# A change to a kernel

A Trainium2 kernel in Tile for eight cores. Each change is traced through the code before it is run; then its result is given, and at the end why.

## The inputs

The reference program's inputs, by name, type and shape, before any split over the cores:

~~~text
x: bfloat16 [2, 256, 56, 56]
L0_conv_w_g: bfloat16 [8, 16, 256]
L0_conv_b_g: bfloat16 [8, 16]
L0_conv_w_theta: bfloat16 [8, 16, 256]
L0_conv_b_theta: bfloat16 [8, 16]
L0_conv_w_phi: bfloat16 [8, 16, 256]
L0_conv_b_phi: bfloat16 [8, 16]
L0_conv_w_out: bfloat16 [256, 128]
L0_conv_b_out: bfloat16 [256]
L0_conv_gamma: bfloat16 [256]
L0_conv_beta: bfloat16 [256]
L0_conv_running_mean: bfloat16 [256]
L0_conv_running_var: bfloat16 [256]
L1_attn_W_attn: bfloat16 [256, 768]
L1_attn_W_proj: bfloat16 [256, 256]
L1_ffn_gate_w: bfloat16 [256, 8]
L1_ffn_gate_b: bfloat16 [8]
L1_ffn_W1: bfloat16 [8, 256, 512]
L1_ffn_b1: bfloat16 [8, 512]
L1_ffn_W2: bfloat16 [8, 512, 256]
L1_ffn_b2: bfloat16 [8, 256]
~~~

## The kernel

This version passes the check below. Parts that the changes do not touch are left out, as marked.

~~~python
from contextlib import ExitStack
import concourse.bass as bass
from concourse import mybir, masks
BF = mybir.dt.bfloat16
F32 = mybir.dt.float32
I32 = mybir.dt.int32
F16 = mybir.dt.float16
U16 = mybir.dt.uint16
U32 = mybir.dt.uint32
ACT = mybir.ActivationFunctionType
ALU = mybir.AluOpType
AX = mybir.AxisListType
R8 = [list(range(8))]
N = 3136
NC = 1568
NR = 196
NT = 392
QB = 392
NE = 8
C = 198
GR = ((0, 6), (6, 8))
def input_shard_spec():
    return {}
def kernel(tc, ins, outs):
    nc = tc.nc
    out = outs[0]
    with ExitStack() as es:
        cst = es.enter_context(tc.sbuf_pool(name="cst", bufs=1))
        wk = es.enter_context(tc.sbuf_pool(name="wk", bufs=2))
# ... lines 30 to 32 left out
        def misc(shape, dt=F32):
            turn[0] ^= 1
            return pA.tile(shape, dt, name="m", tag="a%d" % turn[0])
        def wide():
            return pS.tile([128, 2, 512], F32, name="S", tag="S")
        ident = cst.tile([128, 128], BF, name="ident")
        masks.make_identity(nc, ident[:])
        warm = cst.tile([128, 512], BF, name="warm")
        nc.vector.memset(warm[:], 0.0)
        ones = cst.tile([128, 128], BF, name="ones")
        nc.vector.memset(ones[:], 1.0 / 256)
        one = cst.tile([98, 128], BF, name="one")
        nc.vector.memset(one[:], 1.0)
        e5 = cst.tile([128, 1], F32, name="e5")
        nc.vector.memset(e5[:], 1e-5)
        rows = cst.tile([44, 128], BF, name="rows")
        nc.vector.memset(rows[:], 0.0)
        nat = {}
        for nm in ("phi", "g", "theta"):
            nat[nm] = cst.tile([128, 257], BF, name="n_" + nm)
        brow = cst.tile([98, 256], BF, name="brow")
        x_sb = cst.tile([128, 2, 2, NT], BF, name="x_sb")
# ... lines 55 to 68 left out
        wout = cst.tile([128, 2, 128], BF, name="wout")
# ... lines 70 to 75 left out
        wat = cst.tile([128, 2, 768], BF, name="wat")
        nc.sync.dma_start(out=wat[:], in_=ins["L1_attn_W_attn"].rearrange("(k p) n -> p k n", p=128))
        wpr = cst.tile([64, 4, 256], BF, name="wpr")
        nc.sync.dma_start(out=wpr[:], in_=ins["L1_attn_W_proj"].rearrange("(h d) n -> d h n", d=64))
        gw = cst.tile([128, 2, 8], BF, name="gw")
        gb = cst.tile([98, 8], BF, name="gb")
        b2 = cst.tile([8, 256], BF, name="b2")
        nc.sync.dma_start(out=b2[:], in_=ins["L1_ffn_b2"][:, :])
        W1 = cst.tile([128, NE, 2, 512], BF, name="W1")
        W2 = cst.tile([128, NE, 4, 256], BF, name="W2")
        bd = cst.tile([128, 128], BF, name="bd")
# ... lines 87 to 92 left out
        Va = cst.tile([128, 25, 128], BF, name="Va")
        nc.gpsimd.memset(Va[:, :, 64:128], 1.0)
        def iota(shape, pattern, base=0, mul=0):
            t = wk.tile(shape, I32, name="io", tag="yb")
            nc.gpsimd.iota(t[:], pattern=pattern, base=base, channel_multiplier=mul)
            return t
        i16 = cst.tile([98, 16], F16, name="i16")
        nc.gpsimd.tensor_copy(i16[:], iota([98, 16], [[1, 16]], base=1)[:])
        i13 = cst.tile([98, 13], F16, name="i13")
        nc.gpsimd.tensor_copy(i13[:], iota([98, 13], [[1, 13]])[:])
        tok = cst.tile([98, 4], F16, name="tok")
        nc.gpsimd.tensor_copy(tok[:], iota([98, 4], [[-98, 4]], base=NT - 1, mul=-1)[:])
        spread = cst.tile([16, 8, 16], F16, name="spread")
        nc.vector.tensor_single_scalar(spread[:], iota([16, 8, 16], [[0, 8], [-1, 16]], mul=1)[:], 0.0, op=ALU.is_equal)
        sel = cst.tile([98, 4, 128], F16, name="sel")
# ... lines 108 to 110 left out
        tcol = cst.tile([98, 4, 25], F16, name="tcol")
# ... lines 112 to 114 left out
        base = cst.tile([98, 8], F32, name="base")
        for e0, e1 in GR:
            nc.gpsimd.tensor_copy(base[:, e0:e1], iota([98, e1 - e0], [[C, e1 - e0]])[:])
        one16 = cst.tile([98, 98], F16, name="one16")
        nc.gpsimd.memset(one16[:], 1.0)
        upper = cst.tile([98, 98], F16, name="upper")
# ... lines 121 to 123 left out
        tie = cst.tile([98, 8], F32, name="tie")
# ... lines 125 to 129 left out
        WT = cst.tile([128, 2, 256], BF, name="WT")
# ... lines 131 to 135 left out
        Mc = cst.tile([128, 2, 16], F32, name="Mc")
        pg = cst.tile([98, 2, 2, 2, 256], BF, name="pg")
# ... lines 138 to 146 left out
        for b in range(2):
# ... lines 148 to 151 left out
            mm = wk.tile([128, 128], F32, name="mm")
            nc.vector.tensor_mul(mm[:], pm[:], bd[:])
            nc.vector.reduce_sum(Mc[:, b], mm[:].rearrange("p (g d) -> p d g", d=16), axis=AX.X)
        Mall = cst.tile([128, 8, 32], F32, name="Mall")
        with tc.collective(replica_groups=R8, shared_outs=[Mall[:]], sems=1) as cc:
            inc = cc.remote_dma_broadcast_einops(Mall[:], Mc[:].rearrange("p b d -> p (b d)"), remote_sem=cc.sems[0],
                                                 repeat="R p f -> S p R f")
            cc.wait_inc(cc.sems[0], inc, acquire=[Mall[:]])
        pt = misc([128, 44], BF)
        nc.tensor.transpose(pt[:], rows[:], ident[0:44, 0:44])
        cols = cst.tile([128, 44], F32, name="cols")
# ... lines 163 to 166 left out
        inv = cst.tile([128, 2], F32, name="inv")
# ... lines 168 to 170 left out
        cb = cst.tile([128, 2], F32, name="cb")
# ... lines 172 to 174 left out
        woT = cst.tile([128, 256], BF, name="woT")
# ... lines 176 to 180 left out
        wac = cst.tile([128, 2, 768], BF, name="wac")
        cen = cst.tile([128, 2, 128], BF, name="cen")
# ... lines 183 to 193 left out
        Ms = cst.tile([128, 32], F32, name="Ms")
        nc.vector.reduce_sum(Ms[:], Mall[:].rearrange("p r f -> p f r"), axis=AX.X)
        AT, bz, T1 = [], [], []
        for b in range(2):
            Mbd = wk.tile([128, 8, 16], BF, name="Mbd")
# ... lines 199 to 203 left out
            T1.append(wk.tile([128, 257], BF, name="T1"))
            (nc.scalar.copy, nc.vector.tensor_copy)[b](T1[b][:], p1[:])
        for b in range(2):
            p2 = wide()
            at = wk.tile([128, 2, 256], BF, name="AT", bufs=3)
# ... lines 209 to 215 left out
            bb = wk.tile([128, 2], F32, name="bz")
# ... lines 217 to 219 left out
        z = cst.tile([128, 2, 2, NT], BF, name="z")
        qk = cst.tile([128, 2, 8, NR], BF, name="qk")
        vT = cst.tile([64, 2, 8, NR], BF, name="vT")
        kq = cst.tile([128, N], BF, name="kq")
        qkf = qk[:].rearrange("p c r t -> p (c r t)")
        vTf = vT[:].rearrange("p c r t -> p (c r t)")
        def moments(src):
            sq = wk.tile([128, 2, NT], BF, name="sq")
            nc.vector.tensor_mul(sq[:], src, src)
            return sq
        def head(c):
# ... lines 231 to 249 left out
            m2 = wk.tile([128, NT], F32, name="m2", bufs=1)
            nc.scalar.activation(m2[:], pm[:], ACT.Square)
            va = wk.tile([128, NT], F32, name="va", bufs=1)
# ... lines 253 to 256 left out
            rs = wk.tile([128, NT], (BF, F32)[c], name="rs%d" % c, bufs=1)
            nc.scalar.activation(rs[:], va[:], ACT.Exp, scale=-0.5)
            yield
            qk_o = wk.tile([128, 8, NR], BF, name="qk_o")
            v_o = wk.tile([64, 8, NR], BF, name="v_o")
# ... lines 262 to 264 left out
            if c == 0:
                raw = wk.tile([128, 4, NT], BF, name="raw", tag="y_o")
                raw2 = wk.tile([128, 2, NT], BF, name="raw2", tag="y_o")
# ... lines 268 to 296 left out
            with tc.collective(replica_groups=R8, shared_outs=[qk[:, c], vT[:, c]], sems=2) as cc:
                inc1 = cc.remote_dma_broadcast_einops(qk[:, c], qk_o[:], remote_sem=cc.sems[0],
                                                      rearrange="R p S f -> S p R f")
                inc2 = cc.remote_dma_broadcast_einops(vT[:, c], v_o[:], remote_sem=cc.sems[1],
                                                      rearrange="R p S f -> S p R f")
                cc.wait_inc(cc.sems[0], inc1, acquire=[qk[:, c]])
                cc.wait_inc(cc.sems[1], inc2, acquire=[vT[:, c]])
        def prep_kq(c):
            for i in range(4):
                sl = slice(NC * c + QB * i, NC * c + QB * i + QB)
                nc.vector.tensor_copy(kq[0:64, sl], qkf[64:128, sl])
                nc.vector.tensor_copy(kq[64:128, sl], qkf[0:64, sl])
        def prep_v(c):
            js = range(0, 13) if c == 0 else range(12, 25)
            end = NC * (c + 1)
            for j0 in range(js[0], js[-1] + 1, 8):
                nj = min(8, js[-1] + 1 - j0)
                pv = misc([128, 8, 64], BF)
                for j in range(j0, j0 + nj):
                    w = min(128, end - 128 * j)
                    nc.tensor.transpose(pv[0:w, j - j0, :], vTf[:, 128 * j:128 * j + w], ident[0:64, 0:64])
                full = nj if 128 * (j0 + nj) <= end else nj - 1
                nc.vector.tensor_copy(Va[:, j0:j0 + full, 0:64], pv[:, 0:full])
                if full < nj:
                    nc.vector.tensor_copy(Va[0:w, j, 0:64], pv[0:w, full])
                yield
        den = {}
        pend = []
        LAG = 3
        def flush(n):
            while len(pend) > n:
                pend.pop(0)()
        worst = cst.tile([128, 6], F32, name="worst")
        nc.gpsimd.memset(worst[:, 4:6], 0.0)
        def row_max(i):
            mrow = wk.tile([1, QB], BF, name="mrow")
            for t in range(4):
                mx = wk.tile([98, 8], F32, name="mx")
                for kb in range(i + 1):
# ... lines 336 to 340 left out
                    else:
                        sd = wk.tile([98, QB], F32, name="d")
# ... lines 343 to 346 left out
                m1 = wk.tile([98, 1], F32, name="m1")
                nc.vector.reduce_max(m1[:], mx[:, 0:i + 1], axis=AX.X)
                m2 = wk.tile([98, 1], BF, name="mneg")
# ... lines 350 to 354 left out
        def attend(i, y_o, hook=None, when=(), mrow=None):
# ... lines 356 to 360 left out
            def group(grp):
                S = wide()
                P = wk.tile([128, 2, QB], BF, name="P", bufs=5)
                lo = [max(0, 128 * j - q0) for j in grp]
                ws = [128 if j < nk - 1 else 32 * (1 + i // 4) for j in grp]
                for u, j in enumerate(grp):
                    side = u if mrow is None else 0
                    a, b = (qkf, kq) if side else (kq, qkf)
                    hs = slice(64 * side, 64 * side + 64)
                    nc.tensor.matmul(S[0:ws[u], u, lo[u]:QB], lhsT=a[hs, 128 * j:128 * j + ws[u]],
                                     rhs=b[hs, q0 + lo[u]:q0 + QB], start=True, stop=(mrow is None))
                    if mrow is not None:
                        nc.tensor.matmul(S[0:ws[u], u, lo[u]:QB], lhsT=one[0:1, 0:ws[u]], rhs=mrow[0:1, lo[u]:QB],
                                         start=False, stop=True)
                if max(lo) == 0 and min(ws) == 128:
                    nc.scalar.activation(P[:, 0:len(grp)], S[:, 0:len(grp), 0:QB], ACT.Exp, scale=0.125)
                else:
                    for u, j in enumerate(grp):
                        nc.scalar.activation(P[0:ws[u], u, lo[u]:], S[0:ws[u], u, lo[u]:QB], ACT.Exp, scale=0.125)
                for u, j in enumerate(grp):
                    w, c0, d1 = ws[u], lo[u], min(QB, 128 * j + 127 - q0)
                    if d1 > c0:
                        nc.gpsimd.affine_select(out=P[0:w, u, c0:d1], in_=P[0:w, u, c0:d1], pattern=[[1, d1 - c0]],
                                                base=q0 + c0 - 128 * j, channel_multiplier=-1,
                                                compare_op=ALU.is_ge, fill=0.0)
                def products():
                    if st["acc"] is None:
                        st["acc"] = [pA.tile([128, QB], F32, name="a", tag="a%d" % u) for u in range(2)]
                    acc = st["acc"]
                    for u, j in enumerate(grp):
                        w, c0 = ws[u], lo[u]
                        nc.tensor.matmul(acc[0][:, c0:], lhsT=Va[0:min(w, 64), j, :], rhs=P[0:min(w, 64), u, c0:],
                                         start=(st["cA"] == 0), stop=(st["cA"] == nk - 1), skip_group_check=True)
                        st["cA"] += 1
                        if w == 128:
                            nc.tensor.matmul(acc[1][:, c0:], lhsT=Va[64:128, j, :], rhs=P[64:128, u, c0:],
                                             start=(st["cB"] == 0), stop=(st["cB"] == nk - 2), skip_group_check=True)
                            st["cB"] += 1
                return products
            def finish():
                acc = st["acc"]
                u = i % 2
                tmp = wk.tile([128, QB], F32, name="tmp", bufs=4)
                nc.vector.tensor_copy(tmp[:], acc[0][:])
                if u == 0:
                    den["den"] = wk.tile([128, QB], F32, name="den")
                    den["num"] = []
                nc.vector.tensor_add(tmp[:], tmp[:], acc[1][:])
                nc.gpsimd.tensor_copy(den["den"][64 * u:64 * u + 64], tmp[64:128])
                den["num"].append(tmp)
                if u == 1:
                    den["rc"] = rc = wk.tile([128, QB], F32, name="rc")
                    den["last"] = normalise(dict(den))
            def normalise(den):
                rc = den["rc"]
                for v in range(4):
                    cs = slice(98 * v, 98 * v + 98)
                    nc.vector.reciprocal(rc[:, cs], den["den"][:, cs])
                    yield
                nc.vector.tensor_tensor_reduce(out=den["den"][:], in0=den["den"][:], in1=rc[:], scale=1.0, scalar=0.0, op0=ALU.add,
                                               op1=ALU.max, accum_out=worst[:, i // 2:i // 2 + 1])
                for v in range(2):
                    r = 2 * ((i - 1 + v) % 4)
                    eng = nc.vector if i == 7 or v == 1 else nc.gpsimd
                    eng.tensor_mul(y_o[:, r:r + 2, :], den["num"][v][0:64].rearrange("p (s t) -> p s t", s=2),
                                   rc[64 * v:64 * v + 64].rearrange("p (s t) -> p s t", s=2))
            for g0 in range(0, nk, 2):
                pv = group(order[g0:g0 + 2])
                last = g0 + 2 >= nk
                def run(pv=pv, last=last):
                    pv()
                    if last:
                        finish()
                pend.append(run)
                flush(LAG)
                for _ in range(when.count(g0 // 2) if when else 0):
                    next(hook, None)
        y = cst.tile([64, 2, 8, NR], BF, name="y")
        def send_y(c, y_o):
            with tc.collective(replica_groups=R8, shared_outs=[y[:, c]], sems=1) as cc:
                inc = cc.remote_dma_broadcast_einops(y[:, c], y_o[:], remote_sem=cc.sems[0],
                                                     rearrange="R p S f -> S p R f")
                cc.wait_inc(cc.sems[0], inc, acquire=[y[:, c]])
        t2 = cst.tile([128, 2, 2, NT], BF, name="t2")
        xn = cst.tile([128, 2, NT, 2], BF, name="xn")
        cwT = cst.tile([8, 2, NT], BF, name="cwT")
        cwd = [nc.dram_tensor("cwd%d" % c, [8, NT], BF) for c in range(2)]
        cwb, wb, ixi, ixo = [None] * 2, [None] * 2, [None] * 2, [None] * 2
        wgd = [nc.dram_tensor("wgd%d" % c, [4, NT], BF) for c in range(2)]
        b2T = cst.tile([128, 2, 8], F32, name="b2T")
        gwc = cst.tile([128, 2, 17], BF, name="gwc")
        def gate_weights():
            nc.vector.tensor_copy(gwc[:, :, 16], ones[:, 0:2])
            nc.vector.tensor_add(tie[:], tie[:], gb[:])
# ... lines 455 to 464 left out
        def rsqrt(v, shape):
            yv = wk.tile(shape, F32, name="nw")
            t = wk.tile(shape, F32, name="nt")
            nc.vector.tensor_single_scalar(yv[:].bitcast(I32), v[:].bitcast(I32), 1, op=ALU.arith_shift_right)
            nc.vector.tensor_scalar(out=yv[:].bitcast(I32), in0=yv[:].bitcast(I32), scalar1=-1.0, scalar2=float(0x5f3759df),
                                    op0=ALU.mult, op1=ALU.add)
            for _ in range(2):
                nc.vector.tensor_mul(t[:], yv[:], yv[:])
                nc.vector.scalar_tensor_tensor(out=t[:], in0=t[:], scalar=-0.5, in1=v[:], op0=ALU.mult, op1=ALU.mult)
                nc.vector.scalar_tensor_tensor(out=yv[:], in0=t[:], scalar=1.5, in1=yv[:], op0=ALU.add, op1=ALU.mult)
            return yv
        def post(c, dense=False):
            for o in range(2):
                pz = misc([128, NT])
                for h in range(4):
                    nc.tensor.matmul(pz[:].rearrange("p (b t) -> p b t", b=2), lhsT=wpr[:, h, 128 * o:128 * o + 128],
                                     rhs=y[:, c, h:h + 5:4, :], start=(h == 0), stop=(h == 3))
                nc.vector.tensor_add(t2[:, c, o], pz[:], z[:, c, o])
                if o == 0:
                    yield
            sq = moments(t2[:, c])
            yield
            pl = misc([98, 4, 18])
            for t in range(4):
                ts = slice(98 * t, 98 * t + 98)
# ... lines 490 to 493 left out
            st = wk.tile([98, 4, 18], F32, name="st")
            nc.vector.tensor_copy(st[:], pl[:])
            va = wk.tile([98, 4], F32, name="var")
# ... lines 497 to 501 left out
            dg = wk.tile([98, 4, 98], BF, name="dg")
            nc.vector.tensor_mul(dg[:], ident[0:98, 0:98].unsqueeze(1).to_broadcast([98, 4, 98]),
                                 rs[:].unsqueeze(2).to_broadcast([98, 4, 98]))
            lx = wk.tile([98, 4, 9], F32, name="lg")
            lg = lx[:, :, 0:8]
            nc.vector.tensor_add(lg, st[:, :, 0:8], st[:, :, 8:16])
            nc.vector.tensor_mul(lg, lg, rs[:].unsqueeze(2).to_broadcast([98, 4, 8]))
            nc.vector.tensor_add(lg, lg, tie[:].unsqueeze(1).to_broadcast([98, 4, 8]))
            m8 = wk.tile([98, 4, 8], F32, name="m8")
            for t in range(4):
                nc.vector.max(m8[:, t], lx[:, t, 0:8])
            mask = wk.tile([98, 4, 8], F16, name="mask")
            nc.vector.tensor_tensor(out=mask[:], in0=lg, in1=m8[:, :, 1:2].to_broadcast([98, 4, 8]), op=ALU.is_ge)
            pp = misc([98, 4, 8])
            nc.tensor.matmul(pp[:], lhsT=upper[:], rhs=mask[:], start=True, stop=False, skip_group_check=True)
            for t in range(3):
                nc.tensor.matmul(pp[:, t + 1:4], lhsT=one16[:], rhs=mask[:, t].unsqueeze(1).to_broadcast([98, 3 - t, 8]),
                                 start=False, stop=(t == 2), skip_group_check=True)
            pi = wk.tile([98, 4, 8], I32, name="pi")
            nc.vector.tensor_copy(pi[:], pp[:])
            hs = wk.tile([98, 2, 4, 8], F32, name="hs")
            nc.vector.tensor_tensor(out=hs[:, 0], in0=lg, in1=m8[:, :, 0:1].to_broadcast([98, 4, 8]), op=ALU.is_ge)
            nc.vector.tensor_sub(hs[:, 1], mask[:], hs[:, 0])
            nc.vector.tensor_copy(lx[:, :, 8:9], m8[:, :, 1:2])
            nc.vector.tensor_sub(lx[:], lx[:], m8[:, :, 0:1].to_broadcast([98, 4, 9]))
            ex = wk.tile([98, 4, 9], F32, name="ex")
            if c == 0:
                nc.scalar.activation(ex[:], lx[:], ACT.Exp)
            else:
                th = wk.tile([98, 4, 9], F32, name="th")
                nc.scalar.activation(th[:], lx[:], ACT.Tanh, scale=0.5)
            yield
            if not dense:
                normalised(c, dg)
                yield
                yield from route(c, pi, mask, hs)
            if c == 1:
                nc.vector.tensor_scalar(out=ex[:], in0=th[:], scalar1=-1.0, scalar2=1.0, op0=ALU.mult, op1=ALU.add)
                nc.vector.reciprocal(ex[:], ex[:])
                nc.vector.scalar_tensor_tensor(out=ex[:], in0=th[:], scalar=1.0, in1=ex[:], op0=ALU.add, op1=ALU.mult)
            sm = wk.tile([98, 4], F32, name="sm")
            nc.vector.reduce_sum(sm[:], ex[:, :, 0:8], axis=AX.X)
            if dense:
                nc.vector.reciprocal(sm[:], sm[:])
                nc.vector.tensor_mul(ex[:, :, 0:8], ex[:, :, 0:8], mask[:])
                cw = wk.tile([98, 4, 8], BF, name="cw")
                nc.vector.tensor_mul(cw[:], ex[:, :, 0:8], sm[:].unsqueeze(2).to_broadcast([98, 4, 8]))
                pt = misc([8, 4, 98], BF)
                for t in range(4):
                    nc.tensor.transpose(pt[:, t], cw[:, t], ident[0:98, 0:98])
                nc.vector.tensor_copy(cwT[:, c], pt[:].rearrange("p t n -> p (t n)"))
                nc.sync.dma_start(out=cwd[c][:, :], in_=cwT[:, c])
                cwb[c] = wk.tile([128, 8, C, 2], BF, name="yb")[:].rearrange("p e t k -> p (e t k)")[:, 0:8 * NT]
# ... lines 555 to 558 left out
            wv = wk.tile([98, 2, 4], F32, name="wv")
            nc.vector.reciprocal(wv[:, 0], sm[:])
            nc.vector.tensor_mul(wv[:, 1], ex[:, :, 8], wv[:, 0])
            late = wk.tile([98, 2, 4], F32, name="late")
            nc.vector.reduce_sum(late[:], hs[:, :, :, GR[1][0]:8], axis=AX.X)
            wg = wk.tile([98, 4, 2, 2], BF, name="wg")
# ... lines 565 to 567 left out
            yield
            pt = misc([4, 4, 98], BF)
            for t in range(4):
                nc.tensor.transpose(pt[:, t], wg[:, t].rearrange("p g k -> p (g k)"), ident[0:98, 0:98])
            wT = wk.tile([4, NT], BF, name="wT", tag="mrow")
            nc.vector.tensor_copy(wT[:], pt[:].rearrange("p t n -> p (t n)"))
            nc.sync.dma_start(out=wgd[c][:, :], in_=wT[:])
            wb[c] = wk.tile([128, 4, NT], BF, name="wb", tag="qk_o")
            nc.sync.dma_start(out=wb[c][:].rearrange("p l t -> p (l t)"),
                              in_=wgd[c][:, :].rearrange("l t -> (l t)").unsqueeze(0).to_broadcast([128, 4 * NT]))
            yield
        def normalised(c, dg):
            pmu, prs = misc([128, NT]), misc([128, NT])
            for k in range(2):
                nc.tensor.matmul(pmu[:], lhsT=ones[:], rhs=t2[:, c, k], start=(k == 0), stop=(k == 1))
            for t in range(4):
                nc.tensor.matmul(prs[:, 98 * t:98 * t + 98], lhsT=one[:], rhs=dg[:, t], start=True, stop=True)
            for k in range(2):
                d = wk.tile([128, NT], F32, name="d")
                nc.vector.tensor_sub(d[:], t2[:, c, k], pmu[:])
                nc.vector.tensor_mul(xn[:, c, :, k], d[:], prs[:])
        def route(c, pi, mask, hs):
            lo = wk.tile([98, 4, 8], I32, name="lo")
            nc.vector.tensor_single_scalar(lo[:], pi[:], 15, op=ALU.bitwise_and)
            l1 = wk.tile([98, 4, 8], F16, name="l1")
            nc.vector.scalar_tensor_tensor(out=l1[:], in0=lo[:], scalar=1.0, in1=mask[:], op0=ALU.add, op1=ALU.mult)
            oa = wk.tile([98, 4, 8, 16], F16, name="oa", tag="m2", bufs=1)
            nc.vector.tensor_tensor(out=oa[:], in0=l1[:].unsqueeze(3).to_broadcast([98, 4, 8, 16]),
                                    in1=i16[:].unsqueeze(1).unsqueeze(1).to_broadcast([98, 4, 8, 16]), op=ALU.is_equal)
            nc.vector.tensor_single_scalar(lo[:], pi[:], 4, op=ALU.arith_shift_right)
            hi = wk.tile([98, 4, 8], F16, name="hi")
            nc.vector.tensor_copy(hi[:], lo[:])
            ob = wk.tile([98, 4, 8, 13], F16, name="ob", tag="va", bufs=1)
            nc.vector.tensor_tensor(out=ob[:], in0=hi[:].unsqueeze(3).to_broadcast([98, 4, 8, 13]),
                                    in1=i13[:].unsqueeze(1).unsqueeze(1).to_broadcast([98, 4, 8, 13]), op=ALU.is_equal)
            nc.vector.tensor_mul(ob[:].rearrange("p t e j -> p t (e j)"), ob[:].rearrange("p t e j -> p t (e j)"),
                                 tok[:].unsqueeze(2).to_broadcast([98, 4, 104]))
            yield
            p16 = misc([16, 8, 13])
            for e in range(NE):
                for t in range(4):
                    nc.tensor.matmul(p16[:, e], lhsT=oa[:, t, e], rhs=ob[:, t, e], start=(t == 0), stop=(t == 3))
            x16 = wk.tile([16, 8, 13], F16, name="x16")
            nc.vector.tensor_copy(x16[:], p16[:])
            px = misc([128, 8, 13])
            nc.tensor.matmul(px[:], lhsT=spread[:].rearrange("p g j -> p (g j)"), rhs=x16[:], start=True, stop=True)
            ixi[c] = wk.tile([128, 8, 13], U16, name="ixi")
            nc.vector.tensor_scalar(out=ixi[c][:], in0=px[:], scalar1=-1.0, scalar2=NT - 1.0, op0=ALU.mult, op1=ALU.add)
            sl = wk.tile([98, 4, 8], F32, name="sl")
            nc.vector.scalar_tensor_tensor(out=sl[:], in0=pi[:], scalar=C - 1.0, in1=base[:].unsqueeze(1).to_broadcast([98, 4, 8]),
                                           op0=ALU.min, op1=ALU.add)
            over = wk.tile([98, 4, 8], F32, name="over")
            nc.vector.tensor_mul(over[:], pi[:], mask[:])
            nc.vector.reduce_max(worst[0:98, 4 + c:5 + c], over[:].rearrange("p t e -> p (t e)"), axis=AX.X)
            nc.vector.tensor_scalar(out=worst[0:98, 4 + c:5 + c], in0=worst[0:98, 4 + c:5 + c], scalar1=C - 0.5, scalar2=1e30,
                                    op0=ALU.is_gt, op1=ALU.mult)
            sh = wk.tile([98, 2, 4, 8], F32, name="sh")
            nc.vector.tensor_mul(sh[:], hs[:], sl[:].unsqueeze(1).to_broadcast([98, 2, 4, 8]))
            sg = wk.tile([98, 4, 2, 2], F16, name="sg")
            with nc.allow_low_precision("whole numbers up to 1583"):
                for g, (e0, e1) in enumerate(GR):
                    nc.vector.reduce_sum(sg[:, :, g].rearrange("p t k -> p k t"), sh[:, :, :, e0:e1], axis=AX.X)
            oc = wk.tile([98, 4, 4, 25], F16, name="oc", tag="rs1", bufs=1)
            nc.vector.tensor_mul(oc[:], tcol[:].unsqueeze(2).to_broadcast([98, 4, 4, 25]),
                                 sg[:].rearrange("p t g k -> p t (g k)").unsqueeze(3).to_broadcast([98, 4, 4, 25]))
            yield
            po = misc([128, 4, 25])
            for t in range(4):
                nc.tensor.matmul(po[:], lhsT=sel[:, t], rhs=oc[:, t],
                                 start=(t == 0), stop=(t == 3))
            ixo[c] = wk.tile([128, 4, 25], U16, name="ixo")
            nc.vector.tensor_copy(ixo[c][:], po[:])
            yield
        allr = [cst.tile([128, 2, 2, 8, NR], BF, name="allr%d" % c) for c in range(2)]
        ov = out.rearrange("b (k p) h w -> p b k (h w)", p=128)
        def experts(c, o0, n, hook=None, when=()):
            sl = slice(o0, o0 + n)
            acc = [pA.tile([128, NT], F32, name="a", tag="a%d" % o) for o in range(2)]
            for o in range(2):
                nc.tensor.matmul(acc[o][:, 0:n], lhsT=b2[:, 128 * o:128 * o + 128], rhs=cwT[:, c, sl], start=True, stop=False)
            def second(e, c2, hh):
                last = e == NE - 1 and c2 == 1
                for u, o in (((0, 0), (1, 0), (0, 1), (1, 1)) if last else ((0, 0), (0, 1), (1, 0), (1, 1))):
                    nc.tensor.matmul(acc[o][:, 0:n], lhsT=W2[:, e, 2 * c2 + u, 128 * o:128 * o + 128], rhs=hh[:, u, 0:n],
                                     start=False, stop=(last and u == 1))
            prev = []
            for e in range(NE):
                for c2 in range(2):
# ... lines 656 to 661 left out
                    hh = wk.tile([128, 4, C], BF, name="hh", bufs=3)[:].rearrange("p q t -> p (q t)")[:, 0:2 * NT].rearrange("p (u t) -> p u t", u=2)
# ... lines 663 to 669 left out
                    for _ in range(when.count(2 * e + c2) if when else 0):
                        next(hook, None)
            for p in prev:
                second(*p)
            snd = x_sb[:, c]
            for o in range(2):
                nc.vector.tensor_add(snd[:, o, 0:n], acc[o][:, 0:n], t2[:, c, o, sl])
            emit(c, snd)
        def emit(c, snd):
            bs = range(2)
            with tc.collective(replica_groups=R8, shared_outs=[allr[c][:, b] for b in bs], sems=2 * len(bs)) as cc:
                incs = []
                for i, b in enumerate(bs):
                    for k in range(2):
                        incs.append(cc.remote_dma_broadcast_einops(
                            allr[c][:, b, k], snd[:, k, NR * i:NR * i + NR], remote_sem=cc.sems[2 * i + k],
                            repeat="R p f -> S p R f"))
                for i, b in enumerate(bs):
                    for k in range(2):
                        cc.wait_inc(cc.sems[2 * i + k], incs[2 * i + k], acquire=[allr[c][:, b, k]])
            for b in bs:
                for k in range(2):
                    nc.sync.dma_start(out=ov[:, b, k, NC * c:NC * c + NC], in_=allr[c][:, b, k].rearrange("p r t -> p (r t)"))
        def words(ap):
            return ap.bitcast(U32)
        xgs = {}
        def fetch(c, e):
            xg = wk.tile([128, C, 2], BF, name="xg", tag="AT", bufs=3)
            nc.gpsimd.indirect_copy(words(xg[:].rearrange("p t k -> p (t k)")), words(xn[:, c].rearrange("p t k -> p (t k)")),
                                    ixi[c][:, e], i_know_this_is_slow=True)
            xgs[c, e] = xg
        def sparse(c, hook=None, when=()):
            yb = wk.tile([128, 8, C, 2], BF, name="yb")
            snd = x_sb[:, c]
            def back(g):
                e0, e1 = GR[g]
                for k in range(2):
                    yg = wk.tile([128, 396, 2], BF, name="yg", tag="P", bufs=5)
                    nc.gpsimd.indirect_copy(words(yg[:].rearrange("p t k -> p (t k)")),
                                            words(yb[:, e0:e1].rearrange("p e t k -> p (e t k)")), ixo[c][:, 2 * g + k],
                                            i_know_this_is_slow=True)
                    m = wk.tile([128, 2, NT], BF, name="sq")
                    nc.vector.tensor_mul(m[:], yg[:, 0:NT].rearrange("p t k -> p k t"),
                                         wb[c][:, 2 * g + k].unsqueeze(1).to_broadcast([128, 2, NT]))
                    nc.vector.tensor_add(snd, m[:], t2[:, c] if g + k == 0 else snd)
            def second(e, hh):
                py = misc([128, 2, C])
                for o in range(2):
                    for q in range(4):
                        nc.tensor.matmul(py[:, o], lhsT=W2[:, e, q, 128 * o:128 * o + 128], rhs=hh[:, q],
                                         start=(q == 0), stop=(q == 3))
                nc.vector.tensor_add(yb[:, e], py[:].rearrange("p o t -> p t o"),
                                     b2T[:, :, e].unsqueeze(1).to_broadcast([128, C, 2]))
                for g in range(2):
                    if e == GR[g][1] - 1:
                        back(g)
            step = [0]
            def advance():
                for _ in range(when.count(step[0])):
                    next(hook, None)
                step[0] += 1
            prev = None
            for e in range(NE):
                for f in range(e, min(e + 3, NE)):
                    if (c, f) not in xgs:
                        fetch(c, f)
                xg = xgs[c, e]
                pf = wide()
                hh = wk.tile([128, 4, C], BF, name="hh", bufs=3)
                for q in range(4):
                    ps = pf[:, q // 2, C * (q % 2):C * (q % 2) + C]
                    for k in range(2):
                        nc.tensor.matmul(ps, lhsT=W1[:, e, k, 128 * q:128 * q + 128], rhs=xg[:, :, k],
                                         start=(k == 0), stop=(k == 1))
                for q in range(4):
                    ps = pf[:, q // 2, C * (q % 2):C * (q % 2) + C]
                    nc.scalar.activation(hh[:, q], ps, ACT.Gelu, bias=b1T[:, 4 * e + q:4 * e + q + 1])
                advance()
                if prev:
                    second(*prev)
                prev = (e, hh)
                advance()
            second(*prev)
            emit(c, snd)
        for _ in head(0):
            pass
        def keep_warm(src, n):
            pd = pA.tile([128, NT], F32, name="a", tag="a1")
            for _ in range(n):
                nc.tensor.matmul(pd[:], lhsT=ones[:], rhs=src, start=True, stop=True)
        order = es.enter_context(ExitStack())
        order.enter_context(tc.manual_schedule(engines={mybir.EngineType.PE, mybir.EngineType.Activation,
                                                        mybir.EngineType.DVE, mybir.EngineType.Pool}))
        def chain(*parts):
            for p in parts:
                if callable(p):
                    p()
                else:
                    for _ in p:
                        yield
            yield
# ... lines 771 to 775 left out
        y_o = [wk.tile([64, 8, NR], BF, name="y_o", tag="y_o") for c in range(2)]
        def run(gen):
            def go():
                for _ in gen() if callable(gen) else gen:
                    pass
            return go
        def last():
            yield from den["last"]
        attend(0, y_o[0], chain(run(lambda: prep_v(0)), h1), (0, 1))
        attend(1, y_o[0], h1, (0, 1, 2, 3))
        attend(2, y_o[0], h1, (0, 1, 3))
        attend(3, y_o[0], chain(last(), (None,), lambda: prep_kq(1), (None,), run(lambda: prep_v(1))),
               (0, 0, 1, 1, 2, 3, 5))
        def weights():
            send_y(0, y_o[0])
            nc.gpsimd.tensor_copy(gw[0:1, 0, 0:1], y[0:1, 0, 0, 0:1])
            nc.gpsimd.tensor_copy(gb[0:1, 0:1], y[0:1, 0, 0, 0:1])
            nc.gpsimd.tensor_copy(W1[0:1, :, 0, 0], y[0:1, 0, :, 0])
            nc.gpsimd.tensor_copy(W2[0:1, :, 0, 0], y[0:1, 0, :, 0])
            nc.sync.dma_start(out=gw[:], in_=ins["L1_ffn_gate_w"].rearrange("(k p) n -> p k n", p=128))
            nc.sync.dma_start(out=gb[:], in_=ins["L1_ffn_gate_b"][:].unsqueeze(0).to_broadcast([98, 8]))
            for e in range(NE):
                nc.sync.dma_start(out=W1[:, e], in_=ins["L1_ffn_W1"][e].rearrange("(k p) n -> p k n", p=128))
                nc.sync.dma_start(out=W2[:, e], in_=ins["L1_ffn_W2"][e].rearrange("(k p) n -> p k n", p=128))
        attend(4, y_o[1], last(), (3, 4, 5, 6, 7))
        p0 = post(0)
        attend(5, y_o[1], chain(weights, (None,), p0), (3, 8, 9))
        attend(6, y_o[1], chain(gate_weights, (None,), p0), (0, 4, 6, 9))
        attend(7, y_o[1], chain(p0, (None,), last()), (0, 1, 2, 3, 4, 5, 6, 7, 7, 8, 9, 10, 11, 12))
        flush(0)
        def hidden():
            yield from den["last"]
            send_y(1, y_o[1])
            yield
            yield from post(1)
            with tc.collective(replica_groups=R8, shared_outs=[wall[:]], sems=1) as cc:
                inc = cc.remote_dma_broadcast_einops(wall[:], worst[:], remote_sem=cc.sems[0], repeat="R p f -> S p R f")
                cc.wait_inc(cc.sems[0], inc, acquire=[wall[:]])
        wall = cst.tile([128, 8, 6], F32, name="wall")
        h = hidden()
        sparse(0, h, tuple(range(16)))
        for _ in h:
            pass
        sparse(1)
        order.close()
        wm = wk.tile([128, 1], F32, name="wm")
        nc.vector.reduce_max(wm[:], wall[:].rearrange("p r f -> p (r f)"), axis=AX.X)
        wf = wk.tile([1, 1], F32, name="wf")
        nc.vector.tensor_max(wf[:], wm[0:1], wm[64:65])
        flag = cst.tile([1, 1], I32, name="flag")
        nc.vector.tensor_single_scalar(flag[:], wf[:], 1e25, op=ALU.is_gt)
        redo = nc.values_load(flag[0:1, 0:1], min_val=0, max_val=1)
        with tc.If(redo > 0):
            for c in range(2):
                yr = wk.tile([64, 8, NR], BF, name="y_o", tag="y_o")
# ... lines 831 to 842 left out
~~~

## The check

Each version is built for the chip and then run in the instruction-level simulator with its race detector on. The run must end, and the outputs must be finite and agree with the reference within bounds. A version can fail by a data race, a semaphore race, a deadlock, NaN or inf, wrong values, a read of memory that it has not written, or a refusal by the build. The simulator fills memory that was never written with NaN and refuses most reads of bytes that still belong to an earlier tile. Tile gives a tile its slot at its first write; tiles of one tag take their slots in the order in which the code first writes them, while other ready work may be reordered; a deadlock over slots is found when the kernel is built.

## Change 1, to the kernel above

~~~diff
--- before.py
+++ after.py
@@ -1,4 +1,5 @@
 from contextlib import ExitStack
+from itertools import islice
 import concourse.bass as bass
 from concourse import mybir, masks
 BF = mybir.dt.bfloat16
@@ -400,30 +401,40 @@
             def finish():
                 acc = st["acc"]
                 u = i % 2
+                us = slice(64 * u, 64 * u + 64)
                 tmp = wk.tile([128, QB], F32, name="tmp", bufs=4)
                 nc.vector.tensor_copy(tmp[:], acc[0][:])
                 if u == 0:
                     den["den"] = wk.tile([128, QB], F32, name="den")
                     den["num"] = []
-                nc.vector.tensor_add(tmp[:], tmp[:], acc[1][:])
-                nc.gpsimd.tensor_copy(den["den"][64 * u:64 * u + 64], tmp[64:128])
+                if i == 7:
+                    nc.vector.tensor_add(den["den"][us], tmp[64:128], acc[1][64:128])
+                    nc.vector.tensor_add(tmp[0:64], tmp[0:64], acc[1][0:64])
+                else:
+                    nc.vector.tensor_add(tmp[:], tmp[:], acc[1][:])
+                    nc.gpsimd.tensor_copy(den["den"][us], tmp[64:128])
                 den["num"].append(tmp)
                 if u == 1:
-                    den["rc"] = rc = wk.tile([128, QB], F32, name="rc")
+                    den["rc"] = wk.tile([128, QB], F32, name="rc")
                     den["last"] = normalise(dict(den))
             def normalise(den):
                 rc = den["rc"]
-                for v in range(4):
-                    cs = slice(98 * v, 98 * v + 98)
-                    nc.vector.reciprocal(rc[:, cs], den["den"][:, cs])
-                    yield
-                nc.vector.tensor_tensor_reduce(out=den["den"][:], in0=den["den"][:], in1=rc[:], scale=1.0, scalar=0.0, op0=ALU.add,
-                                               op1=ALU.max, accum_out=worst[:, i // 2:i // 2 + 1])
+                if i == 7:
+                    nc.scalar.activation(rc[:], den["den"][:], ACT.Ln)
+                    nc.scalar.activation(rc[:], rc[:], ACT.Exp, scale=-1.0)
+                else:
+                    for v in range(4):
+                        cs = slice(98 * v, 98 * v + 98)
+                        nc.vector.reciprocal(rc[:, cs], den["den"][:, cs])
+                        yield
                 for v in range(2):
                     r = 2 * ((i - 1 + v) % 4)
                     eng = nc.vector if i == 7 or v == 1 else nc.gpsimd
                     eng.tensor_mul(y_o[:, r:r + 2, :], den["num"][v][0:64].rearrange("p (s t) -> p s t", s=2),
                                    rc[64 * v:64 * v + 64].rearrange("p (s t) -> p s t", s=2))
+                yield
+                nc.vector.tensor_tensor_reduce(out=den["den"][:], in0=den["den"][:], in1=rc[:], scale=1.0, scalar=0.0, op0=ALU.add,
+                                               op1=ALU.max, accum_out=worst[:, i // 2:i // 2 + 1])
             for g0 in range(0, nk, 2):
                 pv = group(order[g0:g0 + 2])
                 last = g0 + 2 >= nk
@@ -473,6 +484,17 @@
                 nc.vector.scalar_tensor_tensor(out=t[:], in0=t[:], scalar=-0.5, in1=v[:], op0=ALU.mult, op1=ALU.mult)
                 nc.vector.scalar_tensor_tensor(out=yv[:], in0=t[:], scalar=1.5, in1=yv[:], op0=ALU.add, op1=ALU.mult)
             return yv
+        def words(ap):
+            return ap.bitcast(U32)
+        xgs = {}
+        def fetch(c, e):
+            xg = wk.tile([128, C, 2], BF, name="xg", tag="AT", bufs=3)
+            nc.gpsimd.indirect_copy(words(xg[:].rearrange("p t k -> p (t k)")), words(xn[:, c].rearrange("p t k -> p (t k)")),
+                                    ixi[c][:, e], i_know_this_is_slow=True)
+            xgs[c, e] = xg
+        def first(c):
+            for e in range(3):
+                fetch(c, e)
         def post(c, dense=False):
             for o in range(2):
                 pz = misc([128, NT])
@@ -512,6 +534,7 @@
                 nc.vector.max(m8[:, t], lx[:, t, 0:8])
             mask = wk.tile([98, 4, 8], F16, name="mask")
             nc.vector.tensor_tensor(out=mask[:], in0=lg, in1=m8[:, :, 1:2].to_broadcast([98, 4, 8]), op=ALU.is_ge)
+            yield
             pp = misc([98, 4, 8])
             nc.tensor.matmul(pp[:], lhsT=upper[:], rhs=mask[:], start=True, stop=False, skip_group_check=True)
             for t in range(3):
@@ -524,17 +547,15 @@
             nc.vector.tensor_sub(hs[:, 1], mask[:], hs[:, 0])
             nc.vector.tensor_copy(lx[:, :, 8:9], m8[:, :, 1:2])
             nc.vector.tensor_sub(lx[:], lx[:], m8[:, :, 0:1].to_broadcast([98, 4, 9]))
+            yield
             ex = wk.tile([98, 4, 9], F32, name="ex")
             if c == 0:
                 nc.scalar.activation(ex[:], lx[:], ACT.Exp)
             else:
                 th = wk.tile([98, 4, 9], F32, name="th")
                 nc.scalar.activation(th[:], lx[:], ACT.Tanh, scale=0.5)
-            yield
             if not dense:
-                normalised(c, dg)
-                yield
-                yield from route(c, pi, mask, hs)
+                yield from route(c, pi, mask, hs, dg)
             if c == 1:
                 nc.vector.tensor_scalar(out=ex[:], in0=th[:], scalar1=-1.0, scalar2=1.0, op0=ALU.mult, op1=ALU.add)
                 nc.vector.reciprocal(ex[:], ex[:])
@@ -577,31 +598,35 @@
                               in_=wgd[c][:, :].rearrange("l t -> (l t)").unsqueeze(0).to_broadcast([128, 4 * NT]))
             yield
         def normalised(c, dg):
-            pmu, prs = misc([128, NT]), misc([128, NT])
-            for k in range(2):
-                nc.tensor.matmul(pmu[:], lhsT=ones[:], rhs=t2[:, c, k], start=(k == 0), stop=(k == 1))
+            prs = misc([128, NT])
             for t in range(4):
                 nc.tensor.matmul(prs[:, 98 * t:98 * t + 98], lhsT=one[:], rhs=dg[:, t], start=True, stop=True)
-            for k in range(2):
-                d = wk.tile([128, NT], F32, name="d")
-                nc.vector.tensor_sub(d[:], t2[:, c, k], pmu[:])
-                nc.vector.tensor_mul(xn[:, c, :, k], d[:], prs[:])
-        def route(c, pi, mask, hs):
+            rb = wk.tile([128, NT], F32, name="d")
+            (nc.vector.tensor_copy, nc.scalar.copy)[c](rb[:], prs[:])
+            for o in range(2):
+                pc = misc([128, NT])
+                for k in range(2):
+                    nc.tensor.matmul(pc[:], lhsT=cen[:, (o + k) % 2], rhs=t2[:, c, k], start=(k == 0), stop=(k == 1))
+                nc.vector.tensor_mul(xn[:, c, :, o], pc[:], rb[:])
+        def route(c, pi, mask, hs, dg):
             lo = wk.tile([98, 4, 8], I32, name="lo")
-            nc.vector.tensor_single_scalar(lo[:], pi[:], 15, op=ALU.bitwise_and)
-            l1 = wk.tile([98, 4, 8], F16, name="l1")
-            nc.vector.scalar_tensor_tensor(out=l1[:], in0=lo[:], scalar=1.0, in1=mask[:], op0=ALU.add, op1=ALU.mult)
-            oa = wk.tile([98, 4, 8, 16], F16, name="oa", tag="m2", bufs=1)
-            nc.vector.tensor_tensor(out=oa[:], in0=l1[:].unsqueeze(3).to_broadcast([98, 4, 8, 16]),
-                                    in1=i16[:].unsqueeze(1).unsqueeze(1).to_broadcast([98, 4, 8, 16]), op=ALU.is_equal)
             nc.vector.tensor_single_scalar(lo[:], pi[:], 4, op=ALU.arith_shift_right)
             hi = wk.tile([98, 4, 8], F16, name="hi")
             nc.vector.tensor_copy(hi[:], lo[:])
             ob = wk.tile([98, 4, 8, 13], F16, name="ob", tag="va", bufs=1)
             nc.vector.tensor_tensor(out=ob[:], in0=hi[:].unsqueeze(3).to_broadcast([98, 4, 8, 13]),
                                     in1=i13[:].unsqueeze(1).unsqueeze(1).to_broadcast([98, 4, 8, 13]), op=ALU.is_equal)
-            nc.vector.tensor_mul(ob[:].rearrange("p t e j -> p t (e j)"), ob[:].rearrange("p t e j -> p t (e j)"),
+            nc.gpsimd.tensor_mul(ob[:].rearrange("p t e j -> p t (e j)"), ob[:].rearrange("p t e j -> p t (e j)"),
                                  tok[:].unsqueeze(2).to_broadcast([98, 4, 104]))
+            lw = wk.tile([98, 4, 8], I32, name="lw")
+            nc.vector.tensor_single_scalar(lw[:], pi[:], 15, op=ALU.bitwise_and)
+            l1 = wk.tile([98, 4, 8], F16, name="l1")
+            nc.vector.scalar_tensor_tensor(out=l1[:], in0=lw[:], scalar=1.0, in1=mask[:], op0=ALU.add, op1=ALU.mult)
+            oa = wk.tile([98, 4, 8, 16], F16, name="oa", tag="m2", bufs=1)
+            nc.vector.tensor_tensor(out=oa[:], in0=l1[:].unsqueeze(3).to_broadcast([98, 4, 8, 16]),
+                                    in1=i16[:].unsqueeze(1).unsqueeze(1).to_broadcast([98, 4, 8, 16]), op=ALU.is_equal)
+            yield
+            normalised(c, dg)
             yield
             p16 = misc([16, 8, 13])
             for e in range(NE):
@@ -609,10 +634,13 @@
                     nc.tensor.matmul(p16[:, e], lhsT=oa[:, t, e], rhs=ob[:, t, e], start=(t == 0), stop=(t == 3))
             x16 = wk.tile([16, 8, 13], F16, name="x16")
             nc.vector.tensor_copy(x16[:], p16[:])
+            yield
             px = misc([128, 8, 13])
             nc.tensor.matmul(px[:], lhsT=spread[:].rearrange("p g j -> p (g j)"), rhs=x16[:], start=True, stop=True)
             ixi[c] = wk.tile([128, 8, 13], U16, name="ixi")
             nc.vector.tensor_scalar(out=ixi[c][:], in0=px[:], scalar1=-1.0, scalar2=NT - 1.0, op0=ALU.mult, op1=ALU.add)
+            first(c)
+            yield
             sl = wk.tile([98, 4, 8], F32, name="sl")
             nc.vector.scalar_tensor_tensor(out=sl[:], in0=pi[:], scalar=C - 1.0, in1=base[:].unsqueeze(1).to_broadcast([98, 4, 8]),
                                            op0=ALU.min, op1=ALU.add)
@@ -679,39 +707,35 @@
             bs = range(2)
             with tc.collective(replica_groups=R8, shared_outs=[allr[c][:, b] for b in bs], sems=2 * len(bs)) as cc:
                 incs = []
-                for i, b in enumerate(bs):
-                    for k in range(2):
+                for k in range(2):
+                    for i, b in enumerate(bs):
                         incs.append(cc.remote_dma_broadcast_einops(
-                            allr[c][:, b, k], snd[:, k, NR * i:NR * i + NR], remote_sem=cc.sems[2 * i + k],
+                            allr[c][:, b, k], snd[:, k, NR * i:NR * i + NR], remote_sem=cc.sems[2 * k + i],
                             repeat="R p f -> S p R f"))
-                for i, b in enumerate(bs):
-                    for k in range(2):
-                        cc.wait_inc(cc.sems[2 * i + k], incs[2 * i + k], acquire=[allr[c][:, b, k]])
-            for b in bs:
-                for k in range(2):
+                for k in range(2):
+                    for i, b in enumerate(bs):
+                        cc.wait_inc(cc.sems[2 * k + i], incs[2 * k + i], acquire=[allr[c][:, b, k]])
+            for k in range(2):
+                for b in bs:
                     nc.sync.dma_start(out=ov[:, b, k, NC * c:NC * c + NC], in_=allr[c][:, b, k].rearrange("p r t -> p (r t)"))
-        def words(ap):
-            return ap.bitcast(U32)
-        xgs = {}
-        def fetch(c, e):
-            xg = wk.tile([128, C, 2], BF, name="xg", tag="AT", bufs=3)
-            nc.gpsimd.indirect_copy(words(xg[:].rearrange("p t k -> p (t k)")), words(xn[:, c].rearrange("p t k -> p (t k)")),
-                                    ixi[c][:, e], i_know_this_is_slow=True)
-            xgs[c, e] = xg
         def sparse(c, hook=None, when=()):
             yb = wk.tile([128, 8, C, 2], BF, name="yb")
             snd = x_sb[:, c]
+            got = {}
             def back(g):
                 e0, e1 = GR[g]
                 for k in range(2):
-                    yg = wk.tile([128, 396, 2], BF, name="yg", tag="P", bufs=5)
+                    yg = got[g, k] = wk.tile([128, 396, 2], BF, name="yg", tag="P", bufs=5)
                     nc.gpsimd.indirect_copy(words(yg[:].rearrange("p t k -> p (t k)")),
                                             words(yb[:, e0:e1].rearrange("p e t k -> p (e t k)")), ixo[c][:, 2 * g + k],
                                             i_know_this_is_slow=True)
-                    m = wk.tile([128, 2, NT], BF, name="sq")
-                    nc.vector.tensor_mul(m[:], yg[:, 0:NT].rearrange("p t k -> p k t"),
-                                         wb[c][:, 2 * g + k].unsqueeze(1).to_broadcast([128, 2, NT]))
-                    nc.vector.tensor_add(snd, m[:], t2[:, c] if g + k == 0 else snd)
+            def combine(g):
+                for o in range(2):
+                    for k in range(2):
+                        m = wk.tile([128, NT], BF, name="sq")
+                        nc.vector.tensor_mul(m[:], got[g, k][:, 0:NT, o], wb[c][:, 2 * g + k])
+                        nc.vector.tensor_add(snd[:, o], m[:], t2[:, c, o] if g + k == 0 else snd[:, o])
+                    yield
             def second(e, hh):
                 py = misc([128, 2, C])
                 for o in range(2):
@@ -750,7 +774,11 @@
                 prev = (e, hh)
                 advance()
             second(*prev)
-            emit(c, snd)
+            def end():
+                for g in range(2):
+                    yield from combine(g)
+                emit(c, snd)
+            return end()
         for _ in head(0):
             pass
         def keep_warm(src, n):
@@ -785,9 +813,8 @@
         attend(1, y_o[0], h1, (0, 1, 2, 3))
         attend(2, y_o[0], h1, (0, 1, 3))
         attend(3, y_o[0], chain(last(), (None,), lambda: prep_kq(1), (None,), run(lambda: prep_v(1))),
-               (0, 0, 1, 1, 2, 3, 5))
+               (0, 0, 1, 1, 2, 2, 3, 5))
         def weights():
-            send_y(0, y_o[0])
             nc.gpsimd.tensor_copy(gw[0:1, 0, 0:1], y[0:1, 0, 0, 0:1])
             nc.gpsimd.tensor_copy(gb[0:1, 0:1], y[0:1, 0, 0, 0:1])
             nc.gpsimd.tensor_copy(W1[0:1, :, 0, 0], y[0:1, 0, :, 0])
@@ -797,26 +824,27 @@
             for e in range(NE):
                 nc.sync.dma_start(out=W1[:, e], in_=ins["L1_ffn_W1"][e].rearrange("(k p) n -> p k n", p=128))
                 nc.sync.dma_start(out=W2[:, e], in_=ins["L1_ffn_W2"][e].rearrange("(k p) n -> p k n", p=128))
-        attend(4, y_o[1], last(), (3, 4, 5, 6, 7))
+        attend(4, y_o[1], last(), (3, 4, 5, 6, 7, 7))
         p0 = post(0)
-        attend(5, y_o[1], chain(weights, (None,), p0), (3, 8, 9))
-        attend(6, y_o[1], chain(gate_weights, (None,), p0), (0, 4, 6, 9))
-        attend(7, y_o[1], chain(p0, (None,), last()), (0, 1, 2, 3, 4, 5, 6, 7, 7, 8, 9, 10, 11, 12))
+        attend(5, y_o[1], chain(lambda: send_y(0, y_o[0]), (None,), weights, (None,), islice(p0, 1), gate_weights, (None,), p0),
+               (0, 3, 5, 6, 7, 9))
+        attend(6, y_o[1], p0, (2, 4, 6, 8, 10))
+        attend(7, y_o[1], chain(p0, (None,), last()), (0, 1, 4, 5, 7, 7, 7, 8, 9, 10, 11, 12, 12))
         flush(0)
-        def hidden():
-            yield from den["last"]
-            send_y(1, y_o[1])
-            yield
-            yield from post(1)
+        wall = cst.tile([128, 8, 6], F32, name="wall")
+        def guard():
             with tc.collective(replica_groups=R8, shared_outs=[wall[:]], sems=1) as cc:
                 inc = cc.remote_dma_broadcast_einops(wall[:], worst[:], remote_sem=cc.sems[0], repeat="R p f -> S p R f")
                 cc.wait_inc(cc.sems[0], inc, acquire=[wall[:]])
-        wall = cst.tile([128, 8, 6], F32, name="wall")
-        h = hidden()
-        sparse(0, h, tuple(range(16)))
+        ends = last()
+        next(ends)
+        send_y(1, y_o[1])
+        h = chain(ends, (None,), post(1))
+        end = sparse(0, h, (4, 5, 6, 7, 8, 9, 10, 11, 12, 13, 14, 15))
         for _ in h:
             pass
-        sparse(1)
+        for _ in sparse(1, chain(end, (None,), guard), (1, 2, 3, 4, 5, 6, 7, 8)):
+            pass
         order.close()
         wm = wk.tile([128, 1], F32, name="wm")
         nc.vector.reduce_max(wm[:], wall[:].rearrange("p r f -> p (r f)"), axis=AX.X)
~~~

### Trace

1. Hunks in order.
 - Import of `islice`.
 - `finish`: for i = 7, the add is split into two DVE adds; `den["den"]` is written from PSUM.
 - `normalise`: Ln/Exp for i = 7, products before `worst`, one more yield.
 - `words`, `fetch` and `xgs` move up; `first` is new (tag "AT", bufs=3).
 - `post`: two yields added, one removed. `normalised` moves into `route` and now uses `cen`, tag "d" and three `misc` tiles.
 - `route`: new tag "lw", Pool multiplies `ob`, and `first(c)` is called.
 - `emit`: semaphore index 2k+i.
 - `sparse`: `combine` is deferred; up to four "P" tiles are kept in `got`.
 - Driver: hook schedules change, and `guard` moves into sparse(1).

2. `finish`, i = 7, u = 1. `us` is 64:128. `den["den"][us]` takes `tmp[64:128]` and `acc[1][64:128]`: one SBUF input and one PSUM input, all starting at partition 64. `tmp[0:64]` is then updated. Rows 0:64 of `den` come from finish(6) through the Pool copy, so Ln reads bytes that are all written. The Trainium skill's PSUM page allows VectorE one PSUM tensor input, and each add has one.

3. `normalise`. rc = exp(-ln(den)); `Va[:, :, 64:128]` is 1.0, so den sums exponentials and is positive. Could the reduce overwrite `den` too early? The products read `num` and `rc` only, and the reduce follows them on DVE after the yield. Rows and formula match the reciprocal.

4. Are all normalisations completed? There are now five yields for i < 7.
 - attend(3) has eight calls: reciprocals at 0,0,1,1; products at 2; reduce and `(None,)` at 2; `prep_kq(1)` at 3; `prep_v(1)` at 5. kq and Va preparation keep their old places.
 - attend(4): finish(3) pops at group 2 (LAG 3), so `last()` at group 3 sees the new generator. Six calls: products at 7, reduce at 7. There are 8 groups (nk 16). `y_o[0]` is whole before `send_y(0)` at group 0 of attend(5).

5. `post` yields, by the printed lines: o=0 (1), moments (2), mask (3), lx (4), `oa` (5), normalised (6), x16 (7), first (8), oc (9), ixo (10), wg (11), wb (12).
 - attend(5) makes six calls: send_y, weights, yield 1 through `islice(p0, 1)`, `gate_weights`, yield 2, yield 3. islice stops after one item without consuming another, and dropping the chain does not close `p0`, which the driver still holds. `gate_weights` precedes the segment holding `pl`.
 - attend(6): yields 4 to 8, the last at group 10 of 0..10.
 - attend(7), by that list: yields 9 to 12 at 0,1,4,5; `(None,)` at 7; normalise(4,5) at 7,7,8,9,10, with its reduce at 11. By that list two calls are spare. Some lines of `post` are left out, so an extra yield there cannot be excluded by print.

6. Lifetimes of the pairs. "tmp" has 4 slots: pair (4,5) lives late into attend(7), pair (6,7) adds two. "den" and "rc" have two slots each, and at most two pairs are live. `den["num"] = []` makes a new list, so the shallow `dict(den)` keeps the old one. These counts fit.

7. `normalised` and PSUM. With `misc` alternating, prs takes one tag, pc0 the other, pc1 the first again. pc1 needs prs released; its only reader, the copy to `rb`, is emitted before. The old code also held two misc tiles, pmu and prs, beside acc, so the count of simultaneously live tiles does not rise. `xn` product reads one PSUM and one SBUF operand.

8. Values of `xn`. `cen[:, (o + k) % 2]` picks block 0 for k = o and block 1 otherwise, the layout of a centring matrix I − 1/256 split into two 128-blocks. Its filling lines are left out; shape [128,2,128] BF fits lhsT, and its being written before is evident from its place beside `wac`. Under that reading the result equals (t2 − mean)·rs.

9. `route`. `lw` is separate from `lo`; `hi` is copied from `lo` before. `ob` on Pool: three F16 SBUF operands, no PSUM. `oa`, `ob`, `oc` on bufs=1 tags have no intervening first write of those tags in printed code. `dg` lives across yields with two slots and one `post` active at a time. `first(c)` follows both `ixi[c]` and `normalised`, so its operands are written.

10. Slots of "AT" in sparse(0). Hook calls fall on steps 4..15. Step 4 drains `ends`; post(1) yield k is at step 4+k, so `first(1)` falls in the advances of e = 6. By then xg(0,7) is fetched but unread; xg(0,5) and xg(0,6) have had their reads emitted. xg(1,0) and xg(1,1) take those slots, and xg(1,2) must wait for the slot of xg(0,7), whose matmuls are emitted later, at e = 7. Is that a cycle?

11. Between them PE runs at most second(5) and DVE at most its write of `yb` and the oc segment; ACT runs no operation needing Pool. The `yg` tiles of `back(0)` are first read by `combine`, in sparse(1). xg(0,7) was written by an earlier Pool instruction, and pf at e = 7 waits only for an earlier Gelu. So PE reaches e = 7 without Pool, frees the slot, and Pool resumes. The architecture page of the Trainium skill gives each engine its own instruction stream; the wait points one way. A cycle would need the e = 7 matmuls to depend on Pool work behind xg(1,2), which no printed line shows.

12. "P" with 5 slots. c = 0 holds four `yg`. In sparse(1), `end` is driven at steps 1..4 (four combine yields), step 5 emits, step 6 runs `guard`. `back(0)` of c = 1 comes after step 12, when those four are released. `wb` has two slots, one per c; "yb" likewise. `combine` gives the same sum per o, starting from t2.

13. `send_y(1)` follows `next(ends)`, which emits Ln, Exp and both products of i = 7; pair (4,5) finished in attend(7). `guard` comes after the i = 7 reduce (step 4) and the column 5 write in route(1). `for _ in h` drains what is left of post(1), and the final loop drains the second `end`, so emit(1) runs before `order.close()`.

14. `emit`: incs are appended k outer, i inner, so index 2k+i matches sems and waits, one semaphore per transfer. SBUF growth is `lw`, 128 bytes in two slots.

15. Weighing: no printed line gives a race, a missing write or a value change. The riskiest access is the write of xg(1,2), waiting for a slot whose reader comes later in the code; it is closed by the e = 7 matmuls `rhs=xg[:, :, k]`, which depend on no later Pool work. Residual doubt rests on the manual order and unseen lines. The forecast is that the version passes.

Verdict before the run: it passes the check (chance of passing: 77 in 100).

### Result

The version passed the check.

## Why change 1 passed

A near version read memory that it had not written, or went out of bounds:

~~~text
concourse.bass_interp.WorkerFailure: Worker process crashed during simulation: 1 (exit code 1), 2 (exit code 1), 3 (exit code 1), 4 (exit code 1), 5 (exit code 1), 6 (exit code 1), 7 (exit code 1), 8 (exit code 1)
Worker 1 raised RuntimeError: Attempt to read data for sbuf tensor Va_164 (id: 26) accessed memory that's partially uninitialized
(The other workers' errors are in this exception's `raised`, and on stderr.)
~~~

From that version to this one (the hunks that bear on the fault; 10 others are left out):

~~~diff
--- before.py
+++ after.py
@@ -809,7 +814,6 @@
         attend(2, y_o[0], h1, (0, 1, 3))
         attend(3, y_o[0], chain(last(), (None,), lambda: prep_kq(1), (None,), run(lambda: prep_v(1))),
-               (0, 0, 1, 1, 2, 3, 5))
+               (0, 0, 1, 1, 2, 2, 3, 5))
         def weights():
-            send_y(0, y_o[0])
             nc.gpsimd.tensor_copy(gw[0:1, 0, 0:1], y[0:1, 0, 0, 0:1])
             nc.gpsimd.tensor_copy(gb[0:1, 0:1], y[0:1, 0, 0, 0:1])
~~~

The easiest thing to break is the hook count of `attend(3)`. The code decides it: each entry of `when` makes one `next(hook, None)`, and a part of a `chain` that is not reached never runs.

The change gives `normalise` a fifth yield for i < 7: four reciprocals, then one between the products and the reduce. `chain(last(), (None,), lambda: prep_kq(1), (None,), run(lambda: prep_v(1)))` therefore needs eight calls: four reciprocals, the products, reduce with `(None,)`, `prep_kq(1)` with `(None,)`, and `prep_v(1)`. The tuple `(0, 0, 1, 1, 2, 2, 3, 5)` has eight.

The near version had the same fifth yield but `(0, 0, 1, 1, 2, 3, 5)`. Its seventh and last call, at group 5, ended after `prep_kq(1)`, so `prep_v(1)` was dropped silently. `prep_v(0)` writes j 0 to 12, and only rows 0:32 of j = 12. Beyond that, `Va` holds only the 1.0 columns from `nc.gpsimd.memset(Va[:, :, 64:128], 1.0)`. That gives `Va_164` "partially uninitialized". The failing read is likely a product of `attend(4)` with j ≥ 12; the message names no instruction.

In the kernel before the change, seven calls sufficed because `normalise` had four yields.

On a chip. No chip run of this version is shown, and a pass in the simulator leaves that open.

The trace in hindsight. The forecast was right. Step 4 decided it: its eight calls, with `prep_v(1)` at 5, recount correctly, and it is the count that the near version missed.

Step 1 is false in "`post`: two yields added, one removed": two are removed, the one after the Tanh and the one after `normalised(c, dg)`. The yield list of step 5 is right nevertheless for the printed lines.

Step 8 rested on a guess about `cen`, whose filling is left out. Step 5 left open unseen yields in `post`, and step 11 an imposed total order across engines. The pass settles that none of these broke the run. Step 15 ranked the slot of xg(1,2) as riskiest; the pass shows no cycle there, while the near version failed at the place that step 4 closed.

To carry over. When a generator driven by a fixed schedule gains a yield, recount the calls in every schedule that drives it and check that the last part of each chain, here `prep_v(1)`, is still reached before its data are read.
